# A change to a kernel

A Trainium2 kernel in raw Bass. Each change is traced through the code before it is run; then its result is given, and at the end why.

## The inputs

The reference program's inputs, by name, type and shape:

~~~text
x: float32 [8, 100, 256]
ctx_1024: float32 [8, 361, 256]
mask_Bx1x1xS2_bf1: bool [8, 1, 1, 361]
g_xattn: float32 [2]
g_ffn: float32 [2]
L0_xattn_Wq: float32 [256, 1024]
L0_xattn_Wkv: float32 [256, 2048]
L0_xattn_Wout: float32 [1024, 256]
L0_xattn_bout: float32 [256]
L0_ffn_w_ln1: float32 [256]
L0_ffn_Wq: float32 [256, 1024]
L0_ffn_Wkva: float32 [256, 64]
L0_ffn_Wkvb: float32 [32, 512]
L0_ffn_Wo: float32 [1024, 256]
L0_ffn_w_ln2: float32 [256]
L0_ffn_Wgate: float32 [256, 8]
L0_ffn_expert_bias: float32 [8]
L0_ffn_Wg: float32 [8, 256, 128]
L0_ffn_Wu: float32 [8, 256, 128]
L0_ffn_Wd: float32 [8, 128, 256]
L0_ffn_sWg: float32 [1, 256, 128]
L0_ffn_sWu: float32 [1, 256, 128]
L0_ffn_sWd: float32 [1, 128, 256]
L1_xattn_w_q: float32 [256, 256]
L1_xattn_b_q: float32 [256]
L1_xattn_w_k: float32 [256, 256]
L1_xattn_b_k: float32 [256]
L1_xattn_w_v: float32 [256, 256]
L1_xattn_b_v: float32 [256]
L1_xattn_w_o: float32 [256, 256]
L1_xattn_b_o: float32 [256]
L1_ffn_centroid: float32 [8, 256]
L1_ffn_Wg: float32 [8, 256, 684]
L1_ffn_bg: float32 [8, 684]
L1_ffn_W1: float32 [8, 256, 684]
L1_ffn_b1: float32 [8, 684]
L1_ffn_W2: float32 [8, 684, 256]
L1_ffn_b2: float32 [8, 256]
~~~

## The kernel

This version passes the check below. Parts that the changes do not touch are left out, as marked.

~~~python
from contextlib import ExitStack
import numpy as np
import concourse.bass as bass
from concourse import mybir
F32 = mybir.dt.float32
BF16 = mybir.dt.bfloat16
F32R = mybir.dt.float32r
U8 = mybir.dt.uint8
ALU = mybir.AluOpType
ACT = mybir.ActivationFunctionType
AX_X = mybir.AxisListType.X
B, S, D = 8, 100, 256
KV = 361
KVE = KV + KV % 2
T = B * S
P = 128
KD = D // P
HALF = T // 2
HB = HALF // S
H0, DH0 = 16, 64
TI0 = H0 * DH0 // P
NC = -(-KV // S)
NOPE = ROPE = LAT = 32
# ... lines 24 to 30 left out
CH = 121
CHS = [CH, CH, KV - 2 * CH]
NEG = -1.0e30
EPS = 1e-5
THETA = 100000.0
def program(nc, t):
    with ExitStack() as ctx:
        base = {}
        def sb(name, shape, dt=F32):
            base[name] = -(-nc.sbuf_base // 32) * 32
            return ctx.enter_context(nc.sbuf_tensor(name, shape, dt))
        def part(name, shape, region, at):
            return nc.alloc_sbuf_tensor_at(name, shape, F32R, offset=base[region] + 4 * at)
        TURN, MIX = 4, 8
        NPC = TURN + 3
        X = sb("X", [P, KD, T])
        Y = sb("Y", [P, KD, T])
        XC = sb("XC", [P, KD, T])
        SQ = sb("SQ", [P, KD, T])
        STD = sb("STD", [P, 2, HALF])
        CTX = sb("CTX", [P, 3, KD, KVE])
        RQ = sb("RQ", [P, 6400])
        RO = sb("RO", [P, 6400])
        RW = sb("RW", [P, 12640])
        RB = sb("RB", [P, 11400])
        WK = sb("WK", [P, 6, 400])
        IDN = sb("IDN", [P, P])
        AVG = sb("AVG", [P, P])
        HS = sb("HS", [P, TI0 * H0])
        CS = sb("CS", [P, 2, S])
        CM = sb("CM", [S, S])
        PAR = sb("PAR", [P, 8])
        RANK = sb("RANK", [S, 8])
        ONES = sb("ONES", [P, S])
        COLS = sb("COLS", [P, 16])
        G4 = sb("G4", [P, 4])
        TG = sb("TG", [P, 4])
        GB = sb("GB", [P, 4])
        SM0 = sb("SM0", [H0, 6, S])
        RT = sb("RT", [S, 14, B * 8])
        RTC = sb("RTC", [S, 8, B])
        EB = sb("EB", [S, 8])
        UNIT = sb("UNIT", [40, 8], F32R)
        B2E = sb("B2E", [40, D])
        SM1 = sb("SM1", [S, 3, 6])
        PS = ctx.enter_context(nc.psum_tensor("PS", [P, 8, 512], F32))
        def cut(region, at, n, parts=P):
            return region[0:parts, at:at + n]
        WQ0 = cut(RW, 0, 2048).rearrange("p (k c) -> p k c", k=KD)
        WKV0 = cut(RW, 2048, 4096).rearrange("p (k c) -> p k c", k=KD)
        WOUT0 = cut(RW, 6144, 2048).rearrange("p (t c) -> p t c", t=TI0)
        PROD = cut(RW, 8192, 1200).rearrange("p (s c) -> p s c", s=3)
        VSB = cut(RW, 9392, 1200).rearrange("p (s c) -> p s c", s=3)
        PV = cut(RW, 10592, 800).rearrange("p (s c) -> p s c", s=2)
        SE = cut(RW, 11392, 1200, H0).rearrange("p (s c) -> p s c", s=3)
        SPREAD = part("SPREAD", [H0, TI0, P], "SQ", 0)
        WKV0H = part("WKV0H", [P, KD, 2 * TI0 * P], "RB", 6912)
        WKV0L = part("WKV0L", [P, KD, 2 * TI0 * P], "RW", 2048)
        CTXH = part("CTXH", [P, 3, KD, KVE], "WK", 0)
        CTXL = part("CTXL", [P, 3, KD, KVE], "CTX", 0)
        OTH = part("OTH", [P, TI0, T], "RQ", 0)
        OTL = part("OTL", [P, TI0, T], "RO", 0)
        WOUT0H = part("WOUT0H", [P, TI0, D], "RW", 0)
        WOUT0L = part("WOUT0L", [P, TI0, D], "RW", 6144)
        PRODH = part("PRODH", [P, 4, HALF], "XC", 0)
        PRODL = part("PRODL", [P, 4, HALF], "Y", 0)
        HSR = part("HSR", [P, TI0 * H0], "RB", 3328 + 4 * HALF)
        SEH = part("SEH", [H0, 2, HALF], "RB", 3328)
        SEL = part("SEL", [H0, 2, HALF], "RB", 3328 + 2 * HALF)
        QT0 = cut(RQ, 0, TI0 * T).rearrange("p (t c) -> p t c", t=TI0)
        OT0 = cut(RO, 0, TI0 * T).rearrange("p (t c) -> p t c", t=TI0)
        WQT = cut(RB, 0, 2048).rearrange("p (t c) -> p t c", t=8)
        GKV = cut(RB, 2048, 1024).rearrange("p (t c) -> p t c", t=8)
        WKVA = cut(RB, 3072, 256).rearrange("p (k c) -> p k c", k=KD)
        WQA = cut(RB, 3328, 2048).rearrange("p (k c) -> p k c", k=KD)
        BDV = cut(RB, 5376, 512).rearrange("p (t c) -> p t c", t=4)
        WO0 = cut(RB, 5888, 1024).rearrange("p (t c) -> p t c", t=4)
        WOA = cut(RB, 6912, 1024).rearrange("p (t c) -> p t c", t=4)
        CK = cut(RB, 7936, 800)
        CK2 = cut(RB, 8736, 800)
        CKM = cut(RB, 0, 1600).rearrange("p (a c) -> p a c", a=2)
        CMB = cut(RB, 1600, S // 2, S).bitcast(BF16)
        IDNB = cut(RB, 1600 + S // 2, S // 2, S).bitcast(BF16)
        PT0 = cut(RB, 9536, 1600, S).rearrange("p (s c) -> p s c", s=2)
        LT = cut(RB, 11136, 256, S).rearrange("p (b c) -> p b c", b=B)
        QP = QT0
        UT = cut(RO, 0, 3200).rearrange("p (t c) -> p t c", t=4)
        SMB = cut(RO, 3200, 800, S).rearrange("p (s c) -> p s c", s=2)
        PB = cut(RO, 4000, 2400, S).rearrange("p (s c) -> p s c", s=3)
        WGU0 = cut(RW, 0, 4608).rearrange("p (w c) -> p w c", w=2 * KD)
        WD0 = cut(RW, 4608, 2304).rearrange("p (t c) -> p t c", t=E0 + 1)
        WGU0L = part("WGU0L", [P, 2 * KD, (E0 + 1) * I0], "RW", 0)
        WD0L = part("WD0L", [P, E0 + 1, D], "RW", 4608)
        WGU0H = part("WGU0H", [P, 2 * KD, (E0 + 1) * I0], "RB", 4480)
        WD0H = part("WD0H", [P, E0 + 1, D], "RB", 9088)
        XH = part("XH", [P, KD, T], "RO", 0)
        XL = part("XL", [P, KD, T], "RO", KD * T)
        HTH = part("HTH", [P, 3, HALF], "RO", 2 * KD * T)
        HTL = part("HTL", [P, 3, HALF], "RO", 2 * KD * T + 3 * HALF)
        WTS = part("WTS", [40, T], "SQ", 0)
        WGT0 = cut(RW, 6912, 16).rearrange("p (k c) -> p k c", k=KD)
        W1A = cut(RW, 6928, 2048).rearrange("p (w k c) -> p w k c", w=4, k=KD)
        MK8 = cut(RW, 8976, 722, S)
        MKB = cut(RW, 9698, 2888, S).rearrange("p (b c) -> p b c", b=B)
        QCH = part("QCH", [P, KD, T], "RQ", 0)
        QCL = part("QCL", [P, KD, T], "RQ", KD * T)
        VP = cut(RQ, 3200, 3072, CH).rearrange("p (s a c d) -> p s a c d", s=2, a=2, c=3)
        KTH = [part("KTH0", [P, KD, KVE], "WK", 4 * HALF), part("KTH1", [P, KD, KVE], "XC", 0)]
        KTL = part("KTL", [P, 2, KD, KVE], "RW", 4480)
        QXH = part("QXH", [P, 2, KD, 8, S], "RO", 0)
        QXL = part("QXL", [P, 2, KD, 8, S], "RO", 3200)
        SMK = SQ[:, :, :].rearrange("p k c -> p (k c)")[0:S, 0:4 * KV].rearrange("p (s c) -> p s c", s=4)
        OT1 = Y
        PC = cut(RB, 8544, NPC * 3 * CH, S).rearrange("p (s c) -> p s c", s=NPC)
        PTC = WK[0:CH, 0:4, 0:3 * S]
        WEB = cut(RQ, 0, E1 * T).rearrange("p (e c) -> p e c", e=E1)
        CHUNK = 4 * CW1 + CT1 * D
        RING = RB[:, 0:2 * CHUNK].rearrange("p (s c) -> p s c", s=2)
        BIAS1 = cut(RW, 0, 2 * NCH1 * CT1)
        WEX = [cut(RW, 192 + 2 * CHUNK + j * T, T) for j in range(5)] + [Y[:, j, :] for j in range(2)]
        UNITX_IN = cut(RB, 8544, (E1 - 1) * P, 40)
        UNITX = part("UNITX", [40, (E1 - 1) * P], "RB", 8544 + (E1 - 1) * P)
        CENT = cut(RW, 96, 16).rearrange("p (k c) -> p k c", k=KD)
        CENT2 = cut(RW, 112, 16).rearrange("p (k c) -> p k c", k=KD)
        CSQ = cut(RW, 144, 8, S)
        CENTSQ = cut(RW, 128, 16).rearrange("p (k c) -> p k c", k=KD)
        RINGH = part("RINGH", [P, 2, CHUNK], "RW", 192)
        RINGL = part("RINGL", [P, 2, CHUNK], "RB", 0)
        B2H = part("B2H", [40, D], "RO", 5600)
        B2L = part("B2L", [40, D], "RO", 5600 + D)
        RTH = part("RTH", [S, B * 8], "RT", 11 * B * 8)
        RTX = RT[:, 6:11, :].rearrange("p a c -> p (a c)").rearrange("p (b c) -> p b c", c=40)
        SIL = WK[:, 0:3, :]
        HT = WK[:, 3:6, :]
        QS = WK[:, 0:3, :]
        SH = WK[:, 3:6, :]
        names = """ld_x0 ld_x1 ld_avg ld_const ld_cols ld_wq0 ld_wkv0 ld_wout0 ld_g ld_ctx0 ld_ctx1 ld_ctx2 ld_b ld_b2
            ld_moe0 ld_c ld_mask ld_d ld_unit ld_ring0 ld_ring1 st_out
            init pads heads tails spread chained gates gate_bias
            n_mean n_xc n_sq n_var n_ln n_rstd n_out
            a_q a_qsb a_wh a_wl a_ch a_cl a_ph a_pl a_rh a_rl a_k a_prod a_sim a_smx a_sub a_exp a_p a_pb a_v a_vsb a_pv a_red a_woh a_wol a_oh a_ol a_old a_out a_osb a_x
# ... lines 172 to 176 left out
        sem = {n: ctx.enter_context(nc.semaphore(n)) for n in names}
        def wait(eng, name, n):
            if n > 0:
                eng.wait_ge(sem[name], n)
        def sig(ins, name, n=1):
            ins.then_inc(sem[name], n)
        def half(n):
            return slice(n * HALF, (n + 1) * HALF)
        def tok(b):
            return slice(b * S, (b + 1) * S)
        NORM = [(X, XC, "layer"), (X, Y, "layer"), (Y, XC, 0), (Y, XC, 2), (X, XC, "layer"), (X, XC, "layer")]
        LAYER = {0: 0, 1: 1, 4: 2, 5: 3}
        SOURCE = [("", lambda n: 0), ("a_x", lambda n: 2 * n + 2), ("n_out", lambda n: 2 + n + 1),
# ... lines 190 to 194 left out
        def ring(e):
            return expert(RING[:, e % 2, :])
        def expert(r):
            return (r[:, 0:2 * CW1].rearrange("p (k c) -> p k c", k=KD),
                    r[:, 2 * CW1:4 * CW1].rearrange("p (k c) -> p k c", k=KD),
                    r[:, 4 * CW1:CHUNK].rearrange("p (m c) -> p m c", m=CT1))
        def weights_of(which, tile):
            if which == 0:
                return WEB[:, tile, :]
            e = tile * P // HID1
            last = min((tile + 1) * P, E1 * HID1) - 1
            return WEB[:, e, :] if last // HID1 == e else WEX[e]
        def spreads(which):
            both = []
            for e in range(E1):
                both.append((UNIT[:, e:e + 1].to_broadcast([40, P]), WEB[:, e, :]))
                if which and e + 1 < E1:
                    both.append((UNITX[:, e * P:(e + 1) * P], WEX[e]))
            return both
        SPREADS = [E1, 2 * E1 - 1]
        def tile_of0(part_, e, down):
            gu, d = {"raw": (WGU0, WD0), "high": (WGU0H, WD0H), "low": (WGU0L, WD0L)}[part_]
            return d[:, e, :] if down else gu[:, :, e * I0:(e + 1) * I0]
        def tile_of(r, m, down):
            if down:
                return expert(r)[2][:, m, :]
            return r[:, 0:4 * CW1].rearrange("p (w c) -> p w c", w=4)[:, :, m * P:(m + 1) * P]
        W_PIECES = [9, 11, 13, 15]
        LAG0 = 3
        def key_bank(b, m):
            return 6 if b == 0 and m == 1 else 7
        def w_piece(w, i):
            return w[:, :, i * (TI0 // 2) * P:(i + 1) * (TI0 // 2) * P]
        SPLIT = CT1
        HEADS1 = [(ti, par, j) for ti in range(KD) for par in range(2) for j in range(4)]
        PARTS = [0, 1, 5, 6, 9, 10, 13]
        PIECES = [2, 7, 11, 14]
        block = ctx.enter_context(nc.Block())
        @block.sync
        def _(sp):
            def load(dst, src, name):
                sig(sp.dma_start(dst, src), name, 16)
# ... lines 237 to 247 left out
            def load_ctx(i):
                b = i % B
                if i >= 3:
                    j = i - 3
                    if j < B:
                        wait(sp, "a_v", TI0 * (j + 1))
                    else:
                        wait(sp, "c_v", 2 * (j - B + 1))
                load(CTX[:, i % 3, :, 0:KV], t["ctxT"][:, b, :, :], f"ld_ctx{i % 3}")
# ... lines 257 to 265 left out
            wait(sp, "a_out", 4)
            wait(sp, "a_red", TI0 * B)
            for dst, name in ((WGU0, "WGU0"), (WD0, "WD0"), (WGT0, "WGT0")):
                load(dst, t[name], "ld_moe0")
# ... lines 270 to 273 left out
            def load_expert(e):
                g, u, d = ring(e)
                if e >= 2:
                    wait(sp, "m_d", N0 + 2 * CT1 * (e - 1))
                load(g, t["WG1"][e], f"ld_ring{e % 2}")
                load(u, t["WU1"][e], f"ld_ring{e % 2}")
                load(d, t["WD1"][e], f"ld_ring{e % 2}")
# ... lines 281 to 298 left out
        def _(pe):
            def mm(out, lhsT, rhs, start, stop):
                return pe.matmul(out, lhsT, rhs, start=start, stop=stop)
            def norm(i):
                src, _, kind = NORM[i]
                for n in range(2):
                    if kind == "layer":
# ... lines 306 to 309 left out
                        for k in range(KD):
                            m = mm(PS[:, 4 + n, 0:HALF], AVG[:, :], src[:, k, half(n)], k == 0, k == KD - 1)
                        sig(m, "n_mean")
                for n in range(2):
                    wait(pe, "n_sq", 2 * i + n + 1)
                    for k in range(KD):
                        m = mm(PS[:, 4 + n, 0:HALF], AVG[:, :], SQ[:, k, half(n)], k == 0, k == KD - 1)
                    sig(m, "n_var")
            wait(pe, "ld_avg", 16)
            norm(0)
            wait(pe, "ld_wq0", 16)
            for i in range(2 * TI0):
# ... lines 322 to 324 left out
                for k in range(KD):
                    m = mm(PS[:, 4 + i % 2, 0:HALF], WQ0[:, k, ti * P:(ti + 1) * P], XC[:, k, half(n)], k == 0, k == 1)
                sig(m, "a_q")
            wait(pe, "a_qsb", 2 * TI0)
            wait(pe, "tails", 1)
            wait(pe, "heads", 1)
            def sim(b, ti):
                i = TI0 * b + ti
                wait(pe, "a_rl", i + 1)
                wait(pe, "a_sub", b - 1)
                wait(pe, "pads", 4)
                out, heads = PS[0:H0, 2 + b % 2, 0:KVE], HSR[:, ti * H0:(ti + 1) * H0]
                mm(out, heads, PRODH[:, i % 4, 0:KVE], ti == 0, False)
                sig(mm(out, heads, PRODL[:, i % 4, 0:KVE], False, ti == TI0 - 1), "a_sim")
            def project_a(out, b, tile):
                cols = slice(tile * P, (tile + 1) * P)
                for k in range(KD):
                    mm(out, WKV0H[:, k, cols], CTXH[:, b % 3, k, :], k == 0, False)
                    mm(out, WKV0H[:, k, cols], CTXL[:, b % 3, k, :], False, False)
                    m = mm(out, WKV0L[:, k, cols], CTXH[:, b % 3, k, :], False, k == 1)
                return m
            def keys(b):
                wait(pe, "a_cl", b + 1)
                for ti in range(TI0):
                    i = TI0 * b + ti
                    wait(pe, "a_prod", i - 1)
                    wait(pe, "a_wl", 1 + ti // 4)
                    wait(pe, "pads", 3)
                    sig(project_a(PS[:, i % 2, 0:KVE], b, ti), "a_k")
                    if ti >= LAG0:
                        sim(b, ti - LAG0)
            def values(b):
                wait(pe, "spread", 1)
                wait(pe, "a_wl", 4)
                for ti in range(TI0):
                    i = TI0 * b + ti
                    wait(pe, "a_vsb", i - 1)
                    sig(project_a(PS[:, 4 + i % 2, 0:KVE], b, TI0 + ti), "a_v")
                    if ti < LAG0 and b + 1 < B:
                        sim(b + 1, TI0 - LAG0 + ti)
                    wait(pe, "a_pl", b + 1)
                    wait(pe, "a_pv", i - 1)
                    mm(PS[:, 6 + i % 2, 0:KVE], SPREAD[:, ti, :], SEH[:, b % 2, 0:KVE], True, False)
                    sig(mm(PS[:, 6 + i % 2, 0:KVE], SPREAD[:, ti, :], SEL[:, b % 2, 0:KVE], False, True), "a_pb")
            def project_out_a(n, mo):
                wait(pe, "a_wol", 2)
                wait(pe, "a_ol", (HB, B - 1)[n])
                if n:
                    wait(pe, "a_old", 1)
                wait(pe, "a_prod", TI0 * B)
                out, cols = PS[:, 2 * n + mo, 0:HALF], slice(mo * P, (mo + 1) * P)
                for ti in range(TI0):
                    mm(out, WOUT0H[:, ti, cols], OTH[:, ti, half(n)], ti == 0, False)
                    mm(out, WOUT0H[:, ti, cols], OTL[:, ti, half(n)], False, False)
                    m = mm(out, WOUT0L[:, ti, cols], OTH[:, ti, half(n)], False, ti == TI0 - 1)
                sig(m, "a_out")
            for b in range(B):
                keys(b)
                if b:
                    values(b - 1)
                else:
                    for ti in range(TI0 - LAG0, TI0):
# ... lines 387 to 393 left out
            for i in range(4):
                wait(pe, "b_wasb", i - 1)
                for ti in range(4):
                    c = i // 2
                    tq = 4 * (i % 2) + ti
                    m = mm(PS[:, 6 + i % 2, ti * P:(ti + 1) * P], WQT[:, tq, c * P:(c + 1) * P], GKV[:, tq, :], True, True)
                sig(m, "b_wa")
            for i in range(2):
                wait(pe, "b_wasb", i + 3)
                for j in range(2):
                    m = mm(PS[:, 6 + i, j * D:(j + 1) * D], BDV[:, 2 * i + j, :], WO0[:, 2 * i + j, :], True, True)
                sig(m, "b_wa")
            norm(1)
            norm(2)
            for n in range(2):
                wait(pe, "n_out", 4 + n + 1)
                wait(pe, "a_osb", 4)
                for k in range(KD):
                    m = mm(PS[:, n, 0:HALF], WKVA[:, k, :], XC[:, k, half(n)], k == 0, k == 1)
                sig(m, "b_ck")
            for b in range(B):
                for k in range(KD):
                    m = mm(PS[0:S, 2, b * LAT:(b + 1) * LAT], XC[:, k, tok(b)], WKVA[:, k, 0:LAT], k == 0, k == 1)
            sig(m, "b_lt")
            wait(pe, "b_wasb", 6)
            for i in range(16):
                n, tq = divmod(i, 8)
                wait(pe, "b_qsb", i - 3)
                for k in range(KD):
                    m = mm(PS[:, 4 + i % 4, 0:HALF], WQA[:, k, tq * P:(tq + 1) * P], XC[:, k, half(n)], k == 0, k == 1)
                sig(m, "b_q")
            def qk(i):
# ... lines 426 to 434 left out
                for par in range(2):
                    bank = 2 * (i % 2) + par
                    mm(PS[0:S, bank, 0:4 * S], IDNB, CMB.unsqueeze(1).to_broadcast([S, 4, S]), True, False)
                    for x in range(4):
                        m = mm(PS[0:S, bank, x * S:(x + 1) * S], QP[:, 4 * g + x, tok(b)], CKM[:, par, tok(b)],
                               False, x == 3)
                sig(m, "b_s")
            def turn(i):
                for q in range(2):
                    wait(pe, ("b_p", "b_p2")[q], i + 1)
                    wait(pe, "b_tsb", 2 * i + q - 1)
                    for x in range(4):
                        m = pe.transpose(PS[0:S, 4 + q, x * S:(x + 1) * S], PB[:, i % 3, (4 * q + x) * S:(4 * q + x + 1) * S],
                                         IDN[0:S, 0:S])
                    sig(m, "b_t")
            def mix(i):
                b, g = divmod(i, 2)
                wait(pe, "b_tsb", 2 * i + 2)
                wait(pe, "b_usb", i - 1)
                for j in range(4):
                    at = (4 * (j % 2) + j // 2) * S
                    rhs = PT0[:, i % 2, at:at + 3 * S].rearrange("p (x c) -> p x c", c=S)[:, 0:3:2, :]
                    m = mm(PS[32 * j:32 * j + 32, 6 + i % 2, 0:2 * S], LT[:, b, :], rhs, True, True)
                sig(m, "b_u")
# ... lines 459 to 491 left out
                def parts(i):
                    e, m_ = tiles[i // 2]
                    if which == 0:
                        gu = [tile_of0(part_, e, 0) for part_ in ("high", "low")]
                        d = [tile_of0(part_, e, 1) for part_ in ("high", "low")]
                    else:
                        gu = [tile_of(slots[:, e % 2, :], m_, 0) for slots in (RINGH, RINGL)]
                        d = [tile_of(slots[:, e % 2, :], m_, 1) for slots in (RINGH, RINGL)]
                    return gu, d
# ... lines 501 to 513 left out
                def down(i):
                    n = i % 2
                    hi, lo = parts(i)[1]
                    wait(pe, "w_lo", before + 2 * (i // 2) + 2)
                    wait(pe, "m_lo", first + i + 1)
                    for mo in range(KD):
                        out, cols = PS[:, 2 * n + mo, 0:HALF], slice(mo * P, (mo + 1) * P)
                        mm(out, hi[:, cols], HTH[:, i % 3, :], which == 0 and i < 2, False)
                        mm(out, hi[:, cols], HTL[:, i % 3, :], False, False)
                        m = mm(out, lo[:, cols], HTH[:, i % 3, :], False, i >= count - 2)
                    sig(m, "m_d")
# ... lines 525 to 607 left out
            def turn_p(i):
                wait(pe, "c_p", i + 1)
                wait(pe, "c_tsb", i - 2)
                for c in range(3):
                    m = pe.transpose(PS[0:CH, 3 + i % 3, c * S:(c + 1) * S], PC[:, i % NPC, c * CH:(c + 1) * CH], IDN[0:S, 0:S])
                sig(m, "c_t")
            def mix_v(i):
                b, (ti, par, j) = i // 16, HEADS1[i % 16]
                wait(pe, "c_tsb", i + 1)
                if i % 16 == 0:
                    wait(pe, "c_vsb", 4 * b + 4)
                    wait(pe, "c_osb", b)
                for c in range(3):
                    at = ti * P + 32 * j
                    m = mm(PS[32 * j:32 * j + 32, 6, ti * S:(ti + 1) * S], VP[0:CHS[c], b % 2, par, c, at:at + 32],
                           PTC[0:CHS[c], i % 4, c * S:(c + 1) * S], par == 0 and c == 0, par == 1 and c == 2)
                sig(m, "c_o")
# ... lines 625 to 647 left out
        def _(act):
# ... lines 649 to 665 left out
            def add_bias(name, first, col, gate, done, slots):
                for i in range(4):
                    n, mo = divmod(i, 2)
                    wait(act, name, i + 1)
                    if i == 0:
                        wait(act, "gate_bias", 4)
                    sig(act.activation(slots[i], PS[:, i, 0:HALF], ACT.Identity, bias=GB[:, col + mo:col + mo + 1],
                                       scale=TG[:, gate:gate + 1]), done)
# ... lines 674 to 678 left out
            def context_hi(b):
                wait(act, f"ld_ctx{b % 3}", 16 * (b // 3 + 1))
                wait(act, "a_v", TI0 * (b - 2))
                sig(act.copy(CTXH[:, b % 3, :, 0:KV], CTX[:, b % 3, :, 0:KV]), "a_ch")
# ... lines 683 to 691 left out
            def exps(b):
                wait(act, "a_sub", b + 1)
                wait(act, "a_p", b)
                sig(act.activation(SE[:, 0, :], SE[:, 0, :], ACT.Exp), "a_exp")
            def vcopy(b):
                wait(act, "init", 1)
                for ti in range(TI0):
                    i = TI0 * b + ti
                    wait(act, "a_v", i + 1)
                    wait(act, "a_pv", i - 2)
                    sig(act.copy(VSB[:, i % 3, 0:KV], PS[:, 4 + i % 2, 0:KV]), "a_vsb")
            def products_hi(b, tis):
                for ti in tis:
                    i = TI0 * b + ti
                    wait(act, "a_prod", i + 1)
                    wait(act, "a_sim", i - 3)
                    sig(act.copy(PRODH[:, i % 4, 0:KV], PROD[:, i % 3, 0:KV]), "a_rh")
            def outs_hi(b):
                wait(act, "a_red", TI0 * (b + 1))
                sig(act.copy(OTH[:, :, tok(b)], OT0[:, :, tok(b)]), "a_oh")
            products_hi(0, range(TI0))
# ... lines 713 to 754 left out
            def exp_b(i):
                wait(act, "b_top", i + 1)
                wait(act, "b_t", 2 * (i - 2))
                wait(act, "b_p", i - 1)
                wait(act, "b_p2", i - 1)
                for x in range(4):
                    act.activation(PB[:, i % 3, (4 + x) * S:(5 + x) * S], PS[0:S, 2 * (i % 2) + 1, x * S:(x + 1) * S],
                                   ACT.Exp, bias=RTC[:, 5 * (i % 2), x:x + 1], scale=0.125,
                                   accum_out=RTC[:, 1 + 2 * (i % 2), 4 + x:5 + x])
                wait(act, "b_sm", i + 1)
                sig(act.activation(PB[:, i % 3, 0:4 * S], SMB[:, i % 2, 0:4 * S], ACT.Exp, scale=0.125), "b_exp")
            def turn_b(i):
                for q in range(2):
                    wait(act, "b_t", 2 * i + q + 1)
                    wait(act, "b_u", i - 1)
                    sig(act.copy(PT0[:, i % 2, 4 * q * S:4 * (q + 1) * S], PS[0:S, 4 + q, 0:4 * S]), "b_tsb")
            def mix_b(i):
                b, g = divmod(i, 2)
                wait(act, "b_u", i + 1)
                sig(act.copy(UT[:, 2 * g:2 * g + 2, tok(b)],
                             PS[:, 6 + i % 2, 0:2 * S].rearrange("p (t c) -> p t c", t=2)), "b_usb")
# ... lines 776 to 783 left out
            def split_hi0(e):
                wait(act, "ld_moe0", 48)
                wait(act, "b_o", 4)
                for down in range(2):
                    sig(act.copy(tile_of0("high", e, down), tile_of0("raw", e, down)), "w_hi")
            def split_hi(e, m):
                wait(act, f"ld_ring{e % 2}", 48 * (e // 2 + 1))
                wait(act, "m_d", N0 + 2 * CT1 * (e - 1) if e > 1 else N0)
                if e:
                    wait(act, "c_out", 4)
                for down in range(2):
                    sig(act.copy(tile_of(RINGH[:, e % 2, :], m, down), tile_of(RING[:, e % 2, :], m, down)), "w_hi")
            def mixture(which, tiles):
                first, count = (0, N0)[which], 2 * len(tiles)
                def gated(i):
                    wait(act, "m_g", first + i + 1)
                    wait(act, "m_h", first + i - 2)
                    bias = 0.0 if which == 0 else BIAS1[:, i // 2:i // 2 + 1]
                    sig(act.activation(SIL[:, i % 3, :], PS[:, 4 + 2 * (i % 2), 0:HALF], ACT.Silu, bias=bias), "m_sil")
# ... lines 803 to 839 left out
            def copies(b, piece):
# ... lines 841 to 849 left out
                if b >= 2:
                    wait(act, "c_o", 16 * (b - 1))
                wait(act, "init", 3)
                wait(act, "c_v", 2 * b + piece - 1)
                for par in range(2):
# ... lines 855 to 868 left out
            def exp_c(i):
                wait(act, "c_max", i + 1)
                wait(act, "c_t", i + 1 - NPC)
                wait(act, "c_rec", i - 5)
                sig(act.activation(PC[:, i % NPC, 0:KV], SMK[:, i % 4, :], ACT.Exp, bias=SM1[:, 0, i % 6:i % 6 + 1],
                                   scale=-1.0, accum_out=SM1[:, 1, i % 6:i % 6 + 1]), "c_exp")
            def turn_c(i):
                wait(act, "c_t", i + 1)
                wait(act, "c_o", i - 3)
                sig(act.copy(PTC[:, i % 4, :], PS[0:CH, 3 + i % 3, 0:3 * S]), "c_tsb")
# ... lines 879 to 897 left out
        def _(pool):
            sig(pool.memset(VSB, 0.0), "init")
            def outs_lo(b):
                wait(pool, "a_oh", b + 1)
                low, raw, high = (a[:, :, tok(b)] for a in (OTL, OT0, OTH))
                sig(pool.tensor_tensor(low, raw, high, ALU.subtract), "a_ol")
# ... lines 904 to 920 left out
            for i in range(16):
                n, tq = divmod(i, 8)
                wait(pool, "b_qsb", i + 1)
                v = lambda a: a.rearrange("p (b i) -> p b i", b=HB)
                co = CS[:, 0, :].unsqueeze(1).to_broadcast([P, HB, S])
                sig(pool.tensor_tensor(v(QP[:, tq, half(n)]), v(QS[:, i % 3, :]), co, ALU.mult), "b_qc")
            for i in range(2 * B):
                wait(pool, "b_inv", i + 1)
                p = PB[:, i % 3, 4 * S:8 * S].rearrange("p (h c) -> p h c", h=4)
                inv = RTC[:, 2 + 2 * (i % 2), 4:8].unsqueeze(2).to_broadcast([S, 4, S])
                sig(pool.tensor_tensor(p, p, inv, ALU.mult), "b_p2")
            wait(pool, "m_x", 4)
            sig(pool.memset(PC[:, :, KV:3 * CH], 0.0), "init")
            sig(pool.memset(VP, 0.0), "init")
            for b in range(B):
                for mo in range(KD):
                    wait(pool, "c_ql", mo + 1 if b < HB else 4)
                    if b >= 2:
                        wait(pool, "c_s", 16 * (b - 1))
                    one = PAR[:, :].unsqueeze(2).to_broadcast([P, 8, S])
                    for dst, src in ((QXH, QCH), (QXL, QCL)):
                        q = src[:, mo, tok(b)].unsqueeze(1).to_broadcast([P, 8, S])
                        sig(pool.tensor_tensor(dst[:, b % 2, mo, :, :], q, one, ALU.mult), "c_qx")
        @block.vector
        def _(dve):
            chain = [0]
            def link(ins):
                chain[0] += 1
                ins.then_inc(sem["chained"], 1)
                dve.wait_ge(sem["chained"], chain[0])
            def norm(i):
                src, dst, kind = NORM[i]
                for n in range(2):
                    if kind == "layer":
                        li = LAYER[i]
                        wait(dve, "n_mean", 2 * li + n + 1)
                        mean = PS[:, 4 + n, 0:HALF].unsqueeze(1).to_broadcast([P, KD, HALF])
                        sig(dve.tensor_tensor(XC[:, :, half(n)], src[:, :, half(n)], mean, ALU.subtract), "n_xc")
                for n in range(2):
                    wait(dve, "n_rstd", 2 * i + n + 1)
                    if kind == "layer":
                        wait(dve, "n_xc", 2 * LAYER[i] + n + 1)
                        rstd = STD[:, n, :].unsqueeze(1).to_broadcast([P, KD, HALF])
                        sig(dve.tensor_tensor(dst[:, :, half(n)], XC[:, :, half(n)], rstd, ALU.mult), "n_out")
                    else:
                        for k in range(KD):
                            ins = dve.scalar_tensor_tensor(XC[:, k, half(n)], src[:, k, half(n)],
                                                           COLS[:, kind + k:kind + k + 1], STD[:, n, :],
                                                           ALU.mult, ALU.mult)
                        sig(ins, "n_out")
            wait(dve, "ld_x0", 16)
# ... lines 972 to 974 left out
            sig(dve.memset(RTX, 0.0), "r_one")
            sig(dve.tensor_copy(UNIT[0:32, :], IDN[0:32, 0:8]), "r_one")
            sig(dve.tensor_copy(UNIT[32:40, :], IDN[32:40, 32:40]), "r_one")
            wait(dve, "r_one", 3)
            sig(dve.tensor_copy(HSR[:, :], HS[:, :]), "heads")
            dve.memset(PS[:, 0:2, KV:HALF], 0.0)
            dve.memset(PS[:, 6:8, KV:HALF], 0.0)
            sig(dve.memset(PS[0:H0, 2:4, KV:HALF], NEG), "tails")
            wait(dve, "init", 1)
            zeros = VSB[:, 0, 0:3 * KD].rearrange("p (s k c) -> p s k c", s=3, k=KD)
            sig(dve.tensor_copy(CTXH[:, :, :, KV:KVE], zeros), "pads")
            sig(dve.tensor_copy(CTXL[:, :, :, KV:KVE], zeros), "pads")
            wait(dve, "gates", 1)
            wait(dve, "ld_cols", 64)
            for i in range(4):
                gate, col = i // 2, (4, 12)[i // 2] + i % 2
                sig(dve.tensor_tensor(GB[:, i:i + 1], COLS[:, col:col + 1], TG[:, gate:gate + 1], ALU.mult), "gate_bias")
            wait(dve, "n_var", 2)
            sig(dve.tensor_copy(SPREAD.rearrange("p t (a d) -> p (t a) d", d=DH0),
                                IDN[0:H0, 0:H0].unsqueeze(2).to_broadcast([H0, H0, DH0])), "spread")
            sig(dve.tensor_scalar(PRODL[:, :, KV:KVE], VSB[:, 0, 0:4].unsqueeze(2), 0.0, None, ALU.add), "pads")
            def context_lo(b):
                wait(dve, "a_ch", b + 1)
                low, raw, high = (a[:, b % 3, :, 0:KV] for a in (CTXL, CTX, CTXH))
                sig(dve.tensor_tensor(low, raw, high, ALU.subtract), "a_cl")
            context_lo(0)
            context_lo(1)
            for i in range(4):
                wait(dve, "a_wh", i + 1)
                sig(dve.tensor_tensor(w_piece(WKV0L, i), w_piece(WKV0, i), w_piece(WKV0H, i), ALU.subtract), "a_wl")
            wait(dve, "a_q", 2 * TI0)
            sig(dve.tensor_scalar(PRODH[:, :, KV:KVE], VSB[:, 0, 0:4].unsqueeze(2), NEG, None, ALU.add), "pads")
            wait(dve, "a_qsb", 2 * TI0)
            def products(b, tis):
                for ti in tis:
                    i = TI0 * b + ti
                    wait(dve, "a_k", i + 1)
                    wait(dve, "a_rl", i - 2)
                    q = QT0[:, ti, tok(b)].unsqueeze(1).to_broadcast([P, NC, S])
                    k = PS[:, i % 2, 0:HALF].rearrange("p (c i) -> p c i", c=NC)
                    out = PROD[:, i % 3, :].rearrange("p (c i) -> p c i", c=NC)
                    sig(dve.tensor_tensor(out, k, q, ALU.mult), "a_prod")
            def softmax_a(b, step):
                s = PS[0:H0, 2 + b % 2, 0:HALF]
                e = SE[:, 0, :].rearrange("p (c i) -> p c i", c=NC)
                if step == 0:
                    wait(dve, "a_sim", TI0 * (b + 1))
                    link(dve.tensor_reduce(SM0[:, 0, :], s.rearrange("p (c i) -> p i c", c=NC), AX_X, ALU.max))
                elif step == 1:
                    top = SM0[:, 0, :].unsqueeze(1).to_broadcast([H0, NC, S])
                    wait(dve, "a_pl", b)
                    sig(dve.tensor_tensor(e, s.rearrange("p (c i) -> p c i", c=NC), top, ALU.subtract), "a_sub")
                elif step == 2:
                    wait(dve, "a_exp", b + 1)
                    link(dve.tensor_reduce(SM0[:, 1, :], SE[:, 0, :].rearrange("p (c i) -> p i c", c=NC), AX_X, ALU.add))
                elif step == 3:
                    link(dve.reciprocal(SM0[:, 2, :], SM0[:, 1, :]))
                elif step == 4:
                    inv = SM0[:, 2, :].unsqueeze(1).to_broadcast([H0, NC, S])
                    sig(dve.tensor_tensor(SE[:, 1, :].rearrange("p (c i) -> p c i", c=NC), e, inv, ALU.mult), "a_p")
                elif step == 5:
                    wait(dve, "a_p", b + 1)
                    wait(dve, "a_pb", TI0 * (b - 1))
                    sig(dve.tensor_copy(SEH[:, b % 2, :], SE[:, 1, :]), "a_ph")
                else:
                    wait(dve, "a_ph", b + 1)
                    sig(dve.tensor_tensor(SEL[:, b % 2, :], SE[:, 1, :], SEH[:, b % 2, :], ALU.subtract), "a_pl")
            def weigh(b):
                for ti in range(TI0):
                    i = TI0 * b + ti
                    wait(dve, "a_pb", i + 1)
                    wait(dve, "a_vsb", i + 1)
                    wait(dve, "a_red", i - 1)
                    if i == 0:
                        wait(dve, "init", 1)
                    sig(dve.tensor_tensor(PV[:, i % 2, :], PS[:, 6 + i % 2, 0:HALF], VSB[:, i % 3, :], ALU.mult), "a_pv")
                    wait(dve, "a_pv", i + 1)
                    sig(dve.tensor_reduce(OT0[:, ti, tok(b)], PV[:, i % 2, :].rearrange("p (c i) -> p i c", c=NC),
                                          AX_X, ALU.add), "a_red")
            for b in range(B):
                for ti in range(TI0):
                    products(b, [ti])
                    if b and ti < 7:
                        softmax_a(b - 1, ti)
                if b:
                    if b + 1 < B:
                        context_lo(b + 1)
                    weigh(b - 1)
            for step in range(7):
                softmax_a(B - 1, step)
            weigh(B - 1)
            wait(dve, "a_oh", B)
            low, raw, high = (a[:, :, tok(B - 1)] for a in (OTL, OT0, OTH))
            sig(dve.tensor_tensor(low, raw, high, ALU.subtract), "a_old")
            def add_to_x(name, done):
                for i in range(4):
                    n, mo = divmod(i, 2)
                    wait(dve, name, i + 1)
                    sig(dve.tensor_tensor(X[:, mo, half(n)], X[:, mo, half(n)], WK[:, i, :], ALU.add), done)
            add_to_x("a_osb", "a_x")
            norm(1)
            wait(dve, "n_out", 4)
            norm(2)
            for n in range(2):
                wait(dve, "b_cks", n + 1)
                co = CS[:, 0, :].unsqueeze(1).to_broadcast([P, HB, S])
                si = CS[:, 1, :].unsqueeze(1).to_broadcast([P, HB, S])
                v = lambda a: a.rearrange("p (b i) -> p b i", b=HB)
                link(dve.stream_shuffle(CK2[:, half(n)], CK[:, half(n)], [q ^ 1 for q in range(32)]))
                link(dve.tensor_tensor(v(CK2[:, half(n)]), v(CK2[:, half(n)]), si, ALU.mult))
                link(dve.tensor_tensor(v(CK[:, half(n)]), v(CK[:, half(n)]), co, ALU.mult))
                for par in range(2):
                    rows = slice(64 * par, 64 * par + 64)
                    sig(dve.tensor_tensor(CKM[rows, par, half(n)], CK[rows, half(n)], CK2[rows, half(n)], ALU.add),
                        "b_cksb")
            wait(dve, "b_wasb", 6)
            sig(dve.tensor_copy(CMB, CM[:, :]), "b_mask")
            sig(dve.tensor_copy(IDNB, IDN[0:S, 0:S]), "b_mask")
            for i in range(16):
                n, tq = divmod(i, 8)
# ... lines 1095 to 1098 left out
                wait(dve, "b_qs", i + 1)
                link(dve.tensor_tensor(v(SH[:, i % 3, :]), v(SH[:, i % 3, :]), si, ALU.mult))
                wait(dve, "b_qc", i + 1)
                sig(dve.tensor_tensor(dst, dst, SH[:, i % 3, :], ALU.add), "b_qr")
            def shift_b(i):
                wait(dve, "b_s", i + 1)
                s = PS[0:S, 2 * (i % 2):2 * (i % 2) + 2, 0:4 * S].rearrange("p a (x c) -> p a x c", x=4)
                out = SMB[:, i % 2, 0:4 * S].rearrange("p (x c) -> p x c", x=4)
                top = RTC[:, 6 + i % 2, :]
                link(dve.tensor_reduce(top.rearrange("p (a x) -> p a x", a=2), s, AX_X, ALU.max))
                wait(dve, "b_exp", i - 1)
                sig(dve.tensor_scalar(RTC[:, 5 * (i % 2), 0:4], top[:, 4:8], -0.125, None, ALU.mult), "b_top")
                sig(dve.tensor_tensor(out, s[:, 0, :, :], top[:, 0:4].unsqueeze(2).to_broadcast([S, 4, S]),
                                      ALU.subtract), "b_sm")
            def divide_b(i):
                wait(dve, "b_exp", i + 1)
                p3 = PB[:, i % 3, :].rearrange("p (h c) -> p h c", h=8)
                wait(dve, "b_p2", i - 1)
                sums, inv = RTC[:, 1 + 2 * (i % 2), :], RTC[:, 2 + 2 * (i % 2), :]
                link(dve.tensor_reduce(sums[:, 0:4], p3[:, 0:4, :], AX_X, ALU.add))
                sig(dve.reciprocal(inv, sums), "b_inv")
                wait(dve, "b_inv", i + 1)
                sig(dve.tensor_tensor(p3[:, 0:4, :], p3[:, 0:4, :], inv[:, 0:4].unsqueeze(2).to_broadcast([S, 4, S]),
                                      ALU.mult), "b_p")
            for i in range(2 * B + 1):
                if i < 2 * B:
# ... lines 1125 to 1133 left out
                def v(i):
                    return RT[:, i, :].rearrange("p (b e) -> p b e", b=B)
                def wide(a):
                    return a.unsqueeze(2).to_broadcast([S, B, 8])
# ... lines 1138 to 1179 left out
            def split_lo0(e):
                for down in range(2):
                    wait(dve, "w_hi", 2 * e + down + 1)
                    sig(dve.tensor_tensor(tile_of0("low", e, down), tile_of0("raw", e, down), tile_of0("high", e, down),
                                          ALU.subtract), "w_lo")
            def split_lo(e, m):
                for down in range(2):
                    wait(dve, "w_hi", 2 * (E0 + 1) + 2 * (CT1 * e + m) + down + 1)
                    raw, hi, lo = (tile_of(a[:, e % 2, :], m, down) for a in (RING, RINGH, RINGL))
                    sig(dve.tensor_tensor(lo, raw, hi, ALU.subtract), "w_lo")
# ... lines 1190 to 1192 left out
                def hidden_lo(i):
                    wait(dve, "m_hi", first + i + 1)
                    h = [a[:, i % 3, :] for a in (HTL, HT, HTH)]
                    sig(dve.tensor_tensor(h[0], h[1], h[2], ALU.subtract), "m_lo")
# ... lines 1197 to 1210 left out
                def gate_up(i):
                    wait(dve, "m_u", first + i + 1)
                    wait(dve, "m_sil", first + i + 1)
                    wait(dve, "m_lo", first + i - 2)
                    col = NCH1 * CT1 + i // 2
                    b1 = 0.0 if which == 0 else BIAS1[:, col:col + 1]
                    sig(dve.scalar_tensor_tensor(HT[:, i % 3, :], PS[:, 5 + 2 * (i % 2), 0:HALF], b1,
                                                 SIL[:, i % 3, :], ALU.add, ALU.mult), "m_h")
# ... lines 1219 to 1260 left out
            def keys_lo(b, ti):
                wait(dve, "c_ksb", 2 * b + ti + 1)
                if b >= 2:
                    wait(dve, "c_s", 16 * (b - 1))
                sig(dve.scalar_tensor_tensor(KTL[:, b % 2, ti, 0:KV], PS[:, key_bank(b, ti), 0:KV], COLS[:, 8 + ti:9 + ti],
                                             KTH[b % 2][:, ti, 0:KV], ALU.add, ALU.subtract), "c_kl")
# ... lines 1267 to 1280 left out
            def top(i):
                b = i // 16
                wait(dve, "c_s", i + 1)
                wait(dve, "c_exp", i - 3)
                sig(dve.tensor_tensor_reduce(SMK[:, i % 4, :], PS[0:S, i % 3, 0:KV], MKB[:, b, :], -0.25, -2.0 * NEG,
                                             ALU.add, ALU.min, SM1[:, 0, i % 6:i % 6 + 1]), "c_max")
            def over(i):
                wait(dve, "c_exp", i + 1)
                sig(dve.reciprocal(SM1[:, 2, i % 6:i % 6 + 1], SM1[:, 1, i % 6:i % 6 + 1]), "c_rec")
                wait(dve, "c_rec", i + 1)
                if i == 0:
                    wait(dve, "init", 3)
                sig(dve.tensor_scalar(PC[:, i % NPC, 0:KV], PC[:, i % NPC, 0:KV], SM1[:, 2, i % 6:i % 6 + 1], None,
                                      ALU.mult), "c_p")
            def outs(b):
                wait(dve, "c_o", 16 * (b + 1))
                for ti in range(KD):
                    ins = dve.tensor_scalar(OT1[:, ti, tok(b)], PS[:, 6, ti * S:(ti + 1) * S],
                                            COLS[:, 10 + ti:11 + ti], None, ALU.add)
                sig(ins, "c_osb")
# ... lines 1301 to 1317 left out
def _rope_tables():
    freqs = (np.float32(1.0) / np.float32(THETA) ** (np.arange(0, ROPE, 2, dtype=np.float32) / np.float32(ROPE)))
    ang = np.outer(np.arange(S, dtype=np.float32), freqs.astype(np.float32)).astype(np.float32)
    tables = np.zeros((P, 2, S), np.float32)
    for p in range(P):
        r = p % 64 - NOPE
        if r < 0:
            tables[p, 0] = 1.0
        else:
            tables[p, 0] = np.cos(ang[:, r // 2])
            tables[p, 1] = np.sin(ang[:, r // 2]) * (-1.0 if r % 2 == 0 else 1.0)
    return tables
def kernel(**inputs):
# ... lines 1331 to 1334 left out
    def rows(w):
        return np.ascontiguousarray(w.reshape(-1, P, w.shape[-1]).transpose(1, 0, 2))
    def col(v):
        return v.reshape(KD, P).T
# ... lines 1339 to 1346 left out
    for ti in range(TI0):
# ... lines 1348 to 1353 left out
    arrays["rank"] = np.tile(np.arange(8, 0, -1, dtype=f), (S, 1))
# ... lines 1355 to 1374 left out
        lo = 64 * (h % 2)
# ... lines 1376 to 1382 left out
    def experts(name, shared):
        w = np.concatenate([a[name], a[shared]], 0)
        return w
# ... lines 1386 to 1391 left out
    def padded(w):
        return np.concatenate([w, np.zeros((rows1 - E1 * HID1,) + w.shape[1:], f)])
# ... lines 1394 to 1397 left out
        cut = (e + 1) * HID1 % P
# ... lines 1399 to 1410 left out
    for name, v in arrays.items():
        arrays[name] = v = np.ascontiguousarray(v)
        t[name] = nc.dram_tensor(name, v.shape, mybir.dt.from_np(v.dtype), kind="ExternalInput").ap()
    t["outT"] = nc.dram_tensor("outT", (P, KD, T), F32, kind="ExternalOutput").ap()
# ... lines 1415 to 1419 left out
~~~

## The check

Each version is built for the chip and then run in the instruction-level simulator with its race detector on. The run must end, and the outputs must be finite and agree with the reference within bounds. A version can fail by a data race, a semaphore race, a deadlock, NaN or inf, wrong values, a read of memory that it has not written, or a refusal by the build. The simulator fills memory that was never written with NaN and refuses most reads of bytes that still belong to an earlier tile.

## Change 1, to the kernel above

~~~diff
--- before.py
+++ after.py
@@ -83,7 +83,7 @@
         VSB = cut(RW, 9392, 1200).rearrange("p (s c) -> p s c", s=3)
         PV = cut(RW, 10592, 800).rearrange("p (s c) -> p s c", s=2)
         SE = cut(RW, 11392, 1200, H0).rearrange("p (s c) -> p s c", s=3)
-        SPREAD = part("SPREAD", [H0, TI0, P], "SQ", 0)
+        SPREAD = part("SPREAD", [32 + H0, TI0, P], "SQ", 0)
         WKV0H = part("WKV0H", [P, KD, 2 * TI0 * P], "RB", 6912)
         WKV0L = part("WKV0L", [P, KD, 2 * TI0 * P], "RW", 2048)
         CTXH = part("CTXH", [P, 3, KD, KVE], "WK", 0)
@@ -95,8 +95,7 @@
         PRODH = part("PRODH", [P, 4, HALF], "XC", 0)
         PRODL = part("PRODL", [P, 4, HALF], "Y", 0)
         HSR = part("HSR", [P, TI0 * H0], "RB", 3328 + 4 * HALF)
-        SEH = part("SEH", [H0, 2, HALF], "RB", 3328)
-        SEL = part("SEL", [H0, 2, HALF], "RB", 3328 + 2 * HALF)
+        SES = part("SES", [32 + H0, 2, HALF], "RB", 3328)
         QT0 = cut(RQ, 0, TI0 * T).rearrange("p (t c) -> p t c", t=TI0)
         OT0 = cut(RO, 0, TI0 * T).rearrange("p (t c) -> p t c", t=TI0)
         WQT = cut(RB, 0, 2048).rearrange("p (t c) -> p t c", t=8)
@@ -354,7 +353,7 @@
                     if ti >= LAG0:
                         sim(b, ti - LAG0)
             def values(b):
-                wait(pe, "spread", 1)
+                wait(pe, "spread", 3)
                 wait(pe, "a_wl", 4)
                 for ti in range(TI0):
                     i = TI0 * b + ti
@@ -364,8 +363,7 @@
                         sim(b + 1, TI0 - LAG0 + ti)
                     wait(pe, "a_pl", b + 1)
                     wait(pe, "a_pv", i - 1)
-                    mm(PS[:, 6 + i % 2, 0:KVE], SPREAD[:, ti, :], SEH[:, b % 2, 0:KVE], True, False)
-                    sig(mm(PS[:, 6 + i % 2, 0:KVE], SPREAD[:, ti, :], SEL[:, b % 2, 0:KVE], False, True), "a_pb")
+                    sig(mm(PS[:, 6 + i % 2, 0:KVE], SPREAD[:, ti, :], SES[:, b % 2, 0:KVE], True, True), "a_pb")
             def project_out_a(n, mo):
                 wait(pe, "a_wol", 2)
                 wait(pe, "a_ol", (HB, B - 1)[n])
@@ -990,8 +988,11 @@
                 gate, col = i // 2, (4, 12)[i // 2] + i % 2
                 sig(dve.tensor_tensor(GB[:, i:i + 1], COLS[:, col:col + 1], TG[:, gate:gate + 1], ALU.mult), "gate_bias")
             wait(dve, "n_var", 2)
-            sig(dve.tensor_copy(SPREAD.rearrange("p t (a d) -> p (t a) d", d=DH0),
-                                IDN[0:H0, 0:H0].unsqueeze(2).to_broadcast([H0, H0, DH0])), "spread")
+            rows_ = SPREAD.rearrange("p t (a d) -> p (t a) d", d=DH0)
+            for lo, n, c in ((0, 32, 0), (32, H0, 32)):
+                sig(dve.tensor_copy(rows_[lo:lo + n], IDN[lo:lo + n, c:c + H0].unsqueeze(2).to_broadcast([n, H0, DH0])),
+                    "spread")
+            sig(dve.tensor_scalar(SES[0:32, :, :], XC[0:32, :, 0:HALF], 0.0, None, ALU.mult), "spread")
             sig(dve.tensor_scalar(PRODL[:, :, KV:KVE], VSB[:, 0, 0:4].unsqueeze(2), 0.0, None, ALU.add), "pads")
             def context_lo(b):
                 wait(dve, "a_ch", b + 1)
@@ -1035,10 +1036,13 @@
                 elif step == 5:
                     wait(dve, "a_p", b + 1)
                     wait(dve, "a_pb", TI0 * (b - 1))
-                    sig(dve.tensor_copy(SEH[:, b % 2, :], SE[:, 1, :]), "a_ph")
+                    if b == 0:
+                        wait(dve, "spread", 3)
+                    sig(dve.tensor_copy(SES[0:H0, b % 2, :], SE[:, 1, :]), "a_ph")
                 else:
                     wait(dve, "a_ph", b + 1)
-                    sig(dve.tensor_tensor(SEL[:, b % 2, :], SE[:, 1, :], SEH[:, b % 2, :], ALU.subtract), "a_pl")
+                    sig(dve.tensor_tensor(SES[32:32 + H0, b % 2, :], SE[:, 1, :], SES[0:H0, b % 2, :], ALU.subtract),
+                        "a_pl")
             def weigh(b):
                 for ti in range(TI0):
                     i = TI0 * b + ti
~~~

### Trace

1. The hunks in order.
- SPREAD grows from [16, 8, 128] to [48, 8, 128] F32R, at SQ offset 0.
- SEH and SEL are replaced by one SES [48, 2, 400] F32R at RB 3328.
- PE `values` waits for `spread` 3 instead of 1.
- The two spread matmuls into bank `6 + i % 2` become one with 48 rows and start and stop both True. It still increments `a_pb` once.
- DVE writes SPREAD in two copies, rows 0..31 and 32..47, then writes SES rows 0..31 as `XC[0:32, :, 0:HALF]` times 0.0. `spread` reaches 3.
- Softmax step 5 writes SES rows 0..15 and waits for `spread` 3 at b = 0.
- Step 6 writes SES rows 32..47 from inputs on rows 0..15.

2. Space. SPREAD takes 8*128 = 1024 words per partition, and SQ holds 2*800 = 1600. SES takes 800 words, RB 3328..4128. Formerly SEH held 3328..4128 and SEL held 4128..4928; HSR starts at 3328+1600 = 4928. WKV0H starts at 6912. The column range only shrinks, while the row count rises from 16 to 48. Among the printed names, WQA (3328..5376), the later RING and RINGL cover the same columns. HSR is written at `heads` and read by every `sim`, and it lies inside WQA's columns on all partitions, so the write of WQA has to come after the last `sim` on rows 16..47 too. The waits of that write are left out; SES is last read at the same `a_pb` as before.

3. Are the new contraction rows right? `rows_` is [48, 16, 64], since 8*128 = 16*64. The first trip (0, 32, 0) copies `IDN[0:32, 0:16]`: row r < 16 has a one at head r, and rows 16..31 are zero. The second trip (32, 16, 32) copies `IDN[32:48, 32:48]`: row 32+r has a one at head r. The broadcast shapes are [32, 16, 64] and [16, 16, 64], equal to the destinations. SES holds high in rows 0..15, zeros in 16..31 and low in 32..47. The product is therefore high[r] + low[r] for each head, the sum that the old pair formed.

4. Is every row that PE reads written under SES? The matmul reads rows 0..47, slot `b % 2`, columns 0..361. Rows 16..31 come from the zeroing, whose output [32, 2, 400] covers both slots; its input is [32, KD=2, 400], the same shape. Rows 0..15 are written in full by step 5 and rows 32..47 in full by step 6. SE columns 361..399 pass through the same softmax as before. No unwritten word reaches PE.

5. Could the factor 0.0 meet NaN in XC? Before this point DVE must have run `norm(0)`. No other place remains: PE's `a_q` needs XC from it, DVE waits for `a_q` 16 soon afterwards, and every line between the `r_one` writes and that wait is printed. The call is thus in left-out lines 972 to 974. It writes XC over both k and both halves with finite normalised values, so times 0.0 gives plus or minus zero, and both add nothing.

6. Is that same-engine read of XC ordered? The VectorE page of the Trainium skill warns that its DRAIN does not make a read after write safe, and that a semaphore does. After `norm(0)` stand the three writes with `r_one` increments and `wait(dve, "r_one", 3)`. The PSUM page calls the VectorE queue strict FIFO, and those increments come from later instructions on it. The read follows that wait, so the XC writes are finished.

7. Who overwrites XC afterwards? PRODH aliases it. The PRODH pad write is a later DVE instruction past the wait on `a_q` 16, with signalled DVE work between. ACT writes PRODH only after `wait(act, "a_prod", i + 1)`, and `a_prod` 1 comes from DVE after the zeroing. PE reads XC for `a_q` at the same time, which is read against read.

8. SPREAD overwriting SQ on rows 16..47: PE's last SQ read signals `n_var`, and `wait(dve, "n_var", 2)` stands before both copies. ACT's squares precede that through `n_sq`. IDN rows 0..39 are already read by the UNIT copies, from the same identity tensor; its load wait is in left-out lines and no DMA line here touches IDN again. The input is no new kind of access.

9. Semaphore counts. `spread` gets exactly three increments, all from DVE in order, so value 3 has one meaning. PE first waits in `values(0)`, after `keys(1)`. DVE issues all three before `context_lo(0)`, so nothing it needs depends on PE's `values`. The step 5 wait at b = 0 finds 3 already issued. No cycle appears.

10. Slot reuse. At b = 0, step 5 overwrites rows 0..15 of slot 0 after `spread` 3, which orders the double write. At b = 1, slot 1 lies behind the same wait in DVE's order. At b = 2, `wait(dve, "a_pb", 8)` says PE finished all eight reads of slot 0 from b = 0. At b = 7 the wait is 48, covering b = 5. Step 6 follows step 5 on DVE and is held by the same wait. It reads rows 0..15 after `wait(dve, "a_ph", b + 1)`. PE waits for `a_pl` b+1, incremented after step 5's copy has completed.

11. Operand rules. Step 6 has `SE[:, 1, :]` and `SES[0:H0]` both in quadrant 0, so the two-input quadrant hazard does not arise. Its output starts at partition 32. The skill's held model records input and output start quadrants separately, which describes instructions whose output quadrant can differ; 16 rows from 32 stay within one quadrant. The zeroing and the copies start at 0 or 32.

12. The matmul: K = 48 from partition 0 on both operands, both F32R, M = 128, N = 362, within one 512-word bank. Dropping the False/True pair leaves one write with start True, so no accumulation depends on older bits. The columns 362..399 that `weigh` reads in banks 6 and 7 still come from the memset of those banks just before the one that signals `tails`; column 361 is written from column 361 of SES as before. Bank reuse stays under `a_pv` i-1: at i = 2 it waits for 1, meaning bank 6 was consumed.

13. Weighing. No ordering gap, unwritten row or changed value was found. The riskiest new access is the zeroing's read of XC, closed by `wait(dve, "r_one", 3)`; next is step 6's output in another quadrant than its inputs, where the remaining doubt is a builder rule on start partitions. The forecast is that the version passes.

Verdict before the run: it passes the check (chance of passing: 86 in 100).

### Result

The version failed with a data race.

~~~text
RaceCondition: Single-core race (core 0)
WRITE(PRODH_58) without proper synchronization with prior op READ(XC) which is DVE instruction #20, but this WRITE is only synchronized with DVE instructions through #7.
Prior Instruction I-10364 : DVE TensorScalarPtr out=[dt.float32r@SES_61_set:[[800, 32], [1, 800]]] in=[dt.float32@XC_set:[[1600, 32], [800, 2], [1, 400]], 0] op0=AluOpType.mult reverse0=False op1=AluOpType.bypass reverse1=False apply_transpose=False is_tensor_scalar_addr=False is_scalar_tensor_tensor=False is_tensor_tensor_scan=False negate_second_output=False  update:S[spread]++1
Current Instruction I-10379 : DVE TensorScalarPtr wait:S[a_q]>=16 out=[dt.float32r@PRODH_58_set+361:[[1600, 128], [400, 4]]] in=[dt.float32@RW_set+9392:[[12640, 128], [1, 4]], -1000000000000000000000000000000] op0=AluOpType.add reverse0=False op1=AluOpType.bypass reverse1=False apply_transpose=False is_tensor_scalar_addr=False is_scalar_tensor_tensor=False is_tensor_tensor_scan=False negate_second_output=False  update:S[pads]++1
~~~

## Trying a fix

The message sets the `PRODH` pad WRITE, I-10379, against an earlier READ of `XC`, DVE instruction #20. That read is the change's new `SES` zeroing, which increments `spread`. `PRODH` lies on `XC` from offset 0, so its pad columns overlap bytes read there. The write waits only for `a_q` 16. PE's `a_q` work needs the normalised `XC` and waits for nothing signalled by the zeroing, so the write is synchronized only through #7, likely the last `r_one` copy. Increments on the instructions between order nothing unless they are waited for, and the only later wait for `spread` on DVE is in softmax step 5. A repair that keeps this read has to put the zeroing's completion before the first reuse of `XC`. `spread` 3 directly before the pad write does this; later `PRODH` writes on ACT follow through `a_prod`.

~~~diff
--- before.py
+++ after.py
@@ -1005,4 +1005,5 @@
                 sig(dve.tensor_tensor(w_piece(WKV0L, i), w_piece(WKV0, i), w_piece(WKV0H, i), ALU.subtract), "a_wl")
             wait(dve, "a_q", 2 * TI0)
+            wait(dve, "spread", 3)
             sig(dve.tensor_scalar(PRODH[:, :, KV:KVE], VSB[:, 0, 0:4].unsqueeze(2), NEG, None, ALU.add), "pads")
             wait(dve, "a_qsb", 2 * TI0)
~~~

The three `spread` increments come from DVE instructions issued before this wait, and nothing else increments it, so value 3 proves the zeroing complete and cannot deadlock. No count or address changes. ACT's writes to `PRODH` inherit the order through `a_prod`. The remaining risk is a second fault in code not yet reached: the 48-row matmul, the step 6 output at partition 32, or a left-out load over the `SES` rows 16..47. None is visible in the printed lines. Chance of passing: 88 in 100.

The patched version passed the check.

The run confirms that the wait orders the pad write behind the zeroing's read, and the check met no further fault (the patched version was not run on a chip). It cures the fault and keeps the whole change. It gives up only DVE's freedom to issue the pad write before the zeroing ends. The same wait directly after the zeroing would serve too. The `spread` wait in softmax step 5 is now redundant.

## Why change 1 failed

The deciding rule comes from the message: queue position on DVE is no synchronisation; a waited semaphore is. Before the change DVE's only reads of XC ahead of the pad write were those of `norm(0)`, whose call stands in left-out lines; `wait(dve, "r_one", 3)` covers them, and PE's reads of XC were covered by `a_q` 16.

Only the checker objects here. Each shared word holds a finite normalised value or `NEG`, and either times 0.0 is a signed zero (chip not run).

The trace in hindsight. Step 7 went wrong. It met the exact pair and closed it with "past the wait on `a_q` 16, with signalled DVE work between". Listing DVE's waits from the zeroing to the pad would have shown the gap: `a_ch`, `a_wh` and `a_q`, none fed by the zeroing.

Step 13 repeated the error: `wait(dve, "r_one", 3)` orders the read behind the writes of XC, but says nothing about the later overwrite. The patched version adds the missing wait for `spread`. Step 6's narrower claim agrees with the message's "through #7". The recounted waits in step 10, 8 at b = 2 and 48 at b = 7, are right.

To carry over. When a change adds a read of a buffer that another name aliases, look for the next write under that alias, on the same engine too. Require a wait that the new read's own increment feeds, or, for a read by a compute instruction, that of a later compute instruction on the same engine, or, for a write on that engine, an explicit drain; signalled work in between is not enough for this checker.
